# A change to a kernel

A Trainium2 kernel in raw Bass. Each change is traced through the code before it is run; then its result is given, and at the end why.

## The inputs

From the reference program:

~~~python
kernel_name = 'mk_conv_attn_hybrid_d2_conv_nchw96_f8f633'
~~~

The reference program's inputs, by name, type and shape:

~~~text
x: float32 [8, 96, 64, 64]
L0_conv_ln1_g: float32 [96]
L0_conv_ln1_b: float32 [96]
L0_conv_skip_scale: float32 [96]
L0_conv_ln2_g: float32 [96]
L0_conv_ln2_b: float32 [96]
L0_conv_skip_scale2: float32 [96]
L0_conv_in_proj_w: float32 [384, 96]
L0_conv_conv2d_w: float32 [192, 1, 3, 3]
L0_conv_conv2d_b: float32 [192]
L0_conv_x_proj_w: float32 [4, 38, 192]
L0_conv_dt_projs_w: float32 [4, 192, 6]
L0_conv_dt_projs_b: float32 [4, 192]
L0_conv_A_logs: float32 [768, 16]
L0_conv_Ds: float32 [768]
L0_conv_out_norm_g: float32 [192]
L0_conv_out_norm_b: float32 [192]
L0_conv_out_proj_w: float32 [96, 192]
L0_conv_cab_w1: float32 [32, 96, 3, 3]
L0_conv_cab_b1: float32 [32]
L0_conv_cab_w2: float32 [96, 32, 3, 3]
L0_conv_cab_b2: float32 [96]
L0_conv_ca_w1: float32 [3, 96, 1, 1]
L0_conv_ca_b1: float32 [3]
L0_conv_ca_w2: float32 [96, 3, 1, 1]
L0_conv_ca_b2: float32 [96]
L1_attn_Wqkv: float32 [96, 288]
L1_attn_bqkv: float32 [288]
L1_attn_Wff: float32 [96, 96]
L1_attn_bff: float32 [96]
L1_ffn_W1: float32 [384, 96]
L1_ffn_b1: float32 [384]
L1_ffn_W2: float32 [96, 384]
L1_ffn_b2: float32 [96]
~~~

## The kernel

This version passes the check below. Parts that the changes do not touch are left out, as marked.

~~~python
import concourse.bass as bass
import numpy as np
from concourse import mybir
from contextlib import ExitStack
F32 = mybir.dt.float32
BF16 = mybir.dt.bfloat16
F16 = mybir.dt.float16
F8 = mybir.dt.float8e5
ALU = mybir.AluOpType
ACT = mybir.ActivationFunctionType
AX_X = mybir.AxisListType.X
NB, C, H, W = 8, 96, 64, 64
L = H * W
DI = 2 * C
DA = 128
DR = DI - DA
NS = 16
RANK = 6
XR3 = 3 * (RANK + 2 * NS)
NDIR = 4
DT0, C_ROW, XROWS = 2 * NS, 4 * NS, 6 * NS
PIECE = DT0 + 2 * RANK
LATE = 16
GROUPS = 32
HEADS = 6
HD = C // HEADS
HID = 4 * C
MT = HID // 128
SQ3 = 3
EPS = 1e-5
CH = 512
NCH = L // CH
RPC = CH // W
SC = 1024
NSC = L // SC
PAD = W + 2
PE_TAPS = 5
HH = H // 2
POOL_ROWS = HH // 4
OWN_ROWS = HH // 4
SLOTS = 2
CREDIT = 4
RING = 7
CRING = 4
BRING = 1
SUMS_AT = ((11,), (12,), (13,), (14,), (15,), (), (0,), (1,), (2,), (3,), (4,), (5,), (6, 7), (8,), (9,), (10,))
OWN_FROM = 6
B_AHEAD = 4
POOLED = (3, 7, 11, 15)
TURNED = slice(1, 16, 4)
# ... lines 51 to 57 stand in the diff
GN_AT = 17
FIRST = 2
STORES = 4
LN_EXP_SET, SOFTPLUS_SET = 6, 24
def column_map():
    at, cols = 0, {}
    for name, shape in (
        ("conv_b", (2,)), ("conv_wr", (9,)), ("dt_b", (6,)), ("ln1", (2,)), ("on", (2, 2)),
        ("w_out", (2, C)), ("skip", (1,)), ("ln2", (2,)), ("cab1_b", (1,)), ("cab2_b", (1,)), ("skip2", (1,)), ("ca1", (SQ3,)), ("ca1_b", (1,)),
        ("ca2", (C,)), ("ca2_b", (1,)), ("wq_t", (C + 1,)), ("w_kv", (2 * C,)), ("w_ff", (C,)),
        ("bff_row", (C,)), ("b1", (MT,)), ("b2", (1,)),
        ("ident", (128,)), ("ones_c", (C,)), ("ones_di", (128,)), ("block3", (C,)), ("groups", (GROUPS,)),
        ("minus_ab", (2,)), ("heads", (C,)), ("shifts", (C,)), ("eps", (1,)), ("one", (1,)),
    ):
        cols[name] = (at, shape)
        at += int(np.prod(shape))
    return cols, at
def phase_columns():
    at, cols = 0, {}
    for name, shape in (("w_in", (512,)), ("w_x3", (NDIR, 3, XR3)), ("cab1", (3, C)), ("cab2", (3, C))):
        cols[name] = (at, shape)
        at += int(np.prod(shape))
    return cols, at
def setup_columns():
    at, cols = 0, {}
    for name, shape in (("conv_w", (9,)), ("a_log", (6, NS)), ("ds", (2, NDIR)), ("dt_w", (8, 128)), ("sel", (2, NS)), ("w1_t", (HID,)), ("w2_t", (MT, C))):
        cols[name] = (at, shape)
        at += int(np.prod(shape))
    return cols, at
def build(nc, x, weights, phase_weights, setup_weights, out, gate_dram, gn_dram):
    bc_dram = nc.dram_tensor("bc", (NDIR, 2, NS, L), F32, kind="Internal").ap()
    cols, n_cols = column_map()
    pcols, n_pcols = phase_columns()
    x3_col, post_col = pcols["w_x3"][0], pcols["cab1"][0]
    scols, n_scols = setup_columns()
    place = [(nc.sbuf_base + 31) // 32 * 32]
    def put(name, shape, dt):
        size = int(np.prod(shape[1:])) * (4 if dt == F32 else 2 if dt in (BF16, F16) else 1)
        t = nc.alloc_sbuf_tensor_at(name, shape, dt, offset=place[0])
        place[0] += (size + 31) // 32 * 32
# ... lines 98 to 126 left out
    def col(name, p=128, i=None):
        first, shape = cols[name]
        ap = wt[0:p, first:first + int(np.prod(shape))]
        if len(shape) == 2:
            ap = ap.rearrange("p (a b) -> p a b", a=shape[0])
        if len(shape) == 3:
            ap = ap.rearrange("p (a b c) -> p a b c", a=shape[0], b=shape[1])
        return ap if i is None else ap[:, i:i + 1]
# ... lines 135 to 182 left out
    delta, du, decay, state, c_sb, b_sb, dbu = (scan_buf(n, r) for n, r in (
        ("delta", 2), ("du", 2), ("decay", 2), ("state", RING), ("c_sb", CRING), ("b_sb", BRING), ("dbu", BRING)))
# ... lines 185 to 188 left out
    rs = big("rs", 3 * KB16)
    gate_a2 = big("gate_a2", B0)
    gate_r2 = big("gate_r2", B1, DR)
    gn_2 = big("gn_2", B2, C)
    x1 = big("x1", KB16, C)
    cen2 = big("cen2", 2 * KB16, C)
    sq2 = big("sq2", 3 * KB16, C)
    rs2 = big("rs2", 0, C)
    cpad = at("cpad", [C, H + 2, W], F32, B0)
    hs = at("hs", [C, H + 2, W], F32, B1)
    cb = big("cb", 2 * KB16, C)
    side = big("side", B2, C)
    x_nat2 = big("x_nat2", C0 + 512 + 4096, C)
    small = at("small", [128, 128], F32, C0)
    post_w = at("post_w", [128, n_pcols - post_col], F32, C0 + 512 + 20480)
    x2 = x1
    cen3 = big("cen3", 3 * KB16, C)
    sq3 = big("sq3", 0, C)
    rs3 = big("rs3", 5 * KB16, C)
    tn = big("tn", 4 * KB16, C + 1)
    kv = at("kv", [128, GROUPS, 2 * C], F32, B0)
    kv_m = at("kv_m", [C, C], F32, B2)
    m_sb = at("m_sb", [C, C], F32, B2 + 512)
    f_sb = at("f_sb", [C + 1, C], F32, B2 + 1024)
    x3 = big("x3", 2 * KB16, C)
    KB1 = CH * 2
    h16 = at("h16", [128, 2, MT, CH], F16, B0)
    h16b = at("h16b", [128, 2, MT, CH], F16, B0 + 6 * KB1)
    h8 = at("h8", [128, 2, MT, CH], F8, B0 + 12 * KB1)
    y16 = at("y16", [C, 2, CH], F16, B0 + 15 * KB1)
    y16b = at("y16b", [C, 2, CH], F16, B0 + 17 * KB1)
    q1 = at("q1", [C, 2, CH], F8, B0 + 19 * KB1)
    setup = at("setup", [128, n_scols], F32, 0)
    dt_r = at("dt_r", [XR3, 8, 128], F32, KB16)
    w_x3_sb = at("w_x3_sb", [128, post_col - x3_col], F32, 2 * KB16)
    w_x3_up = at("w_x3_up", [128, post_col - x3_col], F32, 3 * KB16)
    with ExitStack() as ctx:
        ps2 = [ctx.enter_context(nc.psum_tensor(f"ps{i}", [128, SC], F32)) for i in range(4)]
        ps = [[t[:, s * CH:(s + 1) * CH] for s in range(SLOTS)] for t in ps2]
        setup_names = """w_loaded setup_act setup_dve setup_pool""".split()
# ... lines 229 to 235 stand in the diff
        yr_copied on_mean_mm on_centered on_squared on_var_mm on_log on_rsqrt on_unit sq_added gated
        out_mm x1_ready ln2_mean_mm ln2_centered ln2_squared ln2_var_mm ln2_log ln2_rsqrt ln2_unit
        cpad_zero ln2_ready hs_zero cab1_mm sides_out side_mm gelu_out cab2_mm cb_out pooled
        pool_mm pool_mean ca1_mm ca1_out ca2_mm ca_ready x_back x1_skipped x2_ready t1_mean_mm t1_centered t1_squared
        t1_var_mm t1_log t1_rsqrt tn_ready tn_one kv_mm kv_copied kvt_mm kvt_out m_mm m_out f_mm f_out
        attn_mm x3_ready t2_mean_mm t2_centered t2_squared t2_var_mm t2_log t2_rsqrt q1_ready h_mm
        h_half h_biased h_quant y_mm y_half y_biased y_ready stored last_stored""".split()
        names = setup_names + prep_names + post_names
        S = {n: ctx.enter_context(nc.semaphore(n)) for n in names}
        xv = x.rearrange("b c h w -> b c (h w)")
        xt = x.rearrange("b c h w -> b (c h w)").rearrange("b (g p c) -> (b g) p c", p=128, c=C)
        ov = out.rearrange("b c h w -> b c (h w)")
        def load_nat(sp, b, nat_in):
            sp.dma_start(x_nat[:, :], xv[b]).then_inc(nat_in, 16)
        def load_tok(sp, b, tok_in):
            for g in range(GROUPS):
                sp.dma_start(x_tok[:, g, :], xt[b * GROUPS + g]).then_inc(tok_in, 16)
        def tables(act, which):
            act.add_instruction(mybir.InstLoadActFuncSet(name=nc.get_next_instruction_name(),
                                                         act_func_set_id=which, ins=[], outs=[]))
        def ln_exp_tables(act):
            tables(act, LN_EXP_SET)
        gn_bank = ps[3][1]
        def group_stats(dve):
            for j in range(NCH):
                group_part(dve, j)
            group_moments(dve)
        def group_part(dve, j):
            dve.bn_stats(gn_work[:, 8 * j:8 * j + 6], x_nat[:, j * CH:(j + 1) * CH]).then_inc(S["gn_stats"], 1)
        def group_moments(dve):
            dve.wait_ge(S["gn_stats"], NCH)
            stats = gn_work[:, 0:64].rearrange("p (j s) -> p j s", s=8)[:, :, 0:6]
            dve.bn_aggr(gn_work[:, 64:66], stats).then_inc(S["gn_dve"], 1)
        def group_mean(pe):
            pe.wait_ge(S["gn_dve"], 1)
            pe.matmul(gn_bank[0:C, 0:1], col("block3", C), gn_work[:, 64:65], start=True, stop=True)\
              .then_inc(S["mean_mm"], 1)
        def group_second(dve):
            dve.wait_ge(S["mean_mm"], 1)
# ... lines 275 to 277 left out
            dve.scalar_tensor_tensor(gn_work[:, 67:68], gn_work[:, 66:67], gn_work[:, 66:67], gn_work[:, 65:66],
                                     ALU.mult, ALU.add).then_inc(S["gn_dve"], 1)
# ... lines 280 to 287 left out
        def group_root(act):
            act.wait_ge(S["gn_mm"], 1)
            act.activation(gn_scale[:, :], gn_bank[0:C, 64:96], ACT.Ln, bias=col("eps", C)).then_inc(S["gn_act"], 1)
            act.wait_ge(S["gn_act"], 1)
            act.activation(gn_scale[:, :], gn_scale[:, :], ACT.Exp, scale=-0.5).then_inc(S["gn_act"], 1)
        def group_shift(dve):
            dve.wait_ge(S["gn_act"], 2)
            dve.scalar_tensor_tensor(gn_shift[:, :], gn_bank[0:C, 32:64], -1.0, gn_scale[:, :], ALU.mult, ALU.mult)\
               .then_inc(S["scales_ready"], 1)
        with nc.Block() as block:
# ... lines 298 to 313 left out
            def _(dve):
# ... lines 315 to 335 left out
                for i in range(2):
                    nc.vector.tensor_scalar(d_diag[:, i, :], col("ident"), d_sum[:, i:i + 1], None, ALU.mult)
# ... lines 338 to 345 left out
                nc.vector.tensor_scalar(a_neg[:, :, :], a_neg[:, :, :], -1.0, None, ALU.mult)
# ... lines 347 to 396 left out
        def ln_root(act, j, bank, var_mm, root, logged, done, p=C):
            act.wait_ge(var_mm, j + 1)
            act.activation(root[:, sl(j)], bank[0:p, :], ACT.Ln, bias=col("eps", p)).then_inc(logged, 1)
            act.wait_ge(logged, j + 1)
            act.activation(root[:, sl(j)], root[:, sl(j)], ACT.Exp, scale=-0.5).then_inc(done, 1)
        def ln_unit(dve, j, cen, root, rooted, unit, done):
            dve.wait_ge(rooted, j + 1)
            dve.tensor_tensor(unit[0:C, sl(j)], cen[:, sl(j)], root[:, sl(j)], ALU.mult).then_inc(done, 1)
        def prep_a(img):
            bank = dict(zip(("turn0", "turn1", "mean", "za", "var", "halo", "xi", "mix"), sum(ps, [])))
            with nc.Block() as block:
# ... lines 408 to 416 left out
                def _(pool):
                    pool.memset(pad_a[:, :, :], 0.0).then_inc(S["pads_zero"], 1)
                    pool.memset(pad_r[:, :, :], 0.0).then_inc(S["pads_zero"], 1)
                    for t in range(PE_TAPS):
                        pool.tensor_tensor(conv_diag[:, t, :], col("ident"), conv_w[:, t:t + 1].broadcast_to([128, 128]),
                                           ALU.mult)
                @block.scalar
                def _(act):
                    ln_exp_tables(act)
                    def affine(j):
                        act.wait_ge(S["ln1_unit"], j + 1)
                        act.activation(cen1[:, sl(j)], cen1[:, sl(j)], ACT.Identity, bias=col("ln1", C, 1),
                                       scale=col("ln1", C, 0)).then_inc(S["ln1_ready"], 1)
                    def z_out(j):
                        act.wait_ge(S["za_mm"], j + 1)
                        act.copy(gate_a[:, sl(j)], bank["za"]).then_inc(S["za_out"], 1)
                        act.wait_ge(S["mix_mm"], j + 1)
                        p = slice(DR, 128) if j < NCH // 2 else slice(0, DR)
                        act.copy(gate_r[p, sl(j % (NCH // 2))], bank["mix"][p, :]).then_inc(S["zr_out"], 1)
# ... lines 436 to 440 left out
                def _(dve):
                    def normalise(j):
# ... lines 443 to 450 left out
                        dve.tensor_tensor(four(gn_t[:, sl(j)]), four(bank[f"turn{j % 2}"][0:C, :]), scale, ALU.mult)\
# ... lines 452 to 519 left out
        def prep_b():
# ... lines 521 to 524 left out
            with nc.Block() as block:
                @block.sync
                def _(sp):
# ... lines 528 to 535 left out
                    sp.dma_start(half_of[:, :, 0:HH], ur_cols[:, :, :]).then_inc(S["ur_in"], 16)
                    sp.dma_start(ur[0:DR, 0:L // 2], ur_rows[0:DR, :]).then_inc(S["ur_in"], 16)
                    sp.dma_start(ur[0:DR, L // 2:L], ur_rows[DR:128, :]).then_inc(S["ur_in"], 16)
                    sp.wait_ge(S["xp_hi"], NCH)
                    for g in range(2):
                        to_parts(sp, 0, 0, g, hi).then_inc(S["parts_in"], 16)
                        to_parts_dt(sp, 0, 0, g, hi).then_inc(S["parts_in"], 16)
                    sp.wait_ge(S["xp_out"], NCH)
                    for g in range(2):
                        for kind in range(2):
                            to_rows(sp, 0, 0, g, kind).then_inc(S["bc_stored"], 16)
                    sp.wait_ge(S["xp_mid"], NCH)
                    for g in range(2):
                        to_parts(sp, 0, 1, g, mid).then_inc(S["parts_in"], 16)
                        to_parts_dt(sp, 0, 1, g, mid).then_inc(S["parts_in"], 16)
                    sp.wait_ge(S["xp_low"], NCH)
                    for g in range(2):
                        to_parts(sp, 0, 2, g, low).then_inc(S["parts_in"], 16)
                        to_parts_dt(sp, 0, 2, g, low).then_inc(S["parts_in"], 16)
                    sp.wait_ge(S["xp_out"], NCH + NCH // 2)
                    for g in range(2):
                        for kind in range(2):
                            to_rows(sp, 1, 0, g, kind).then_inc(S["bc_stored"], 16)
                    sp.wait_ge(S["gates_stored"], 48)
                    sp.wait_ge(S["bc_stored"], 8 * 16)
                    sp.wait_ge(S["parts_in"], 12 * 16)
                @block.gpsimd
                def _(pool):
                    def tap_times(t):
                        tap = pad_r[:, t // 3:t // 3 + POOL_ROWS, t % 3:t % 3 + W]
                        pool.tensor_scalar(rc(conv_tap[:, t % 2, :] if t else conv_acc[:, 0:CH]), tap,
                                           col("conv_wr")[:, t:t + 1], None, ALU.mult).then_inc(S["conv_p"], 1)
# ... lines 568 to 577 left out
                    pool.wait_ge(S["ur_in"], 48)
                    pool.wait_ge(S["xp_mm"], NCH)
                    for k in (1, 3):
                        pool.memset(parts[0:6 * NS, k, :], 0.0).then_inc(S["parts_zero"], 1)
                @block.tensor
                def _(pe):
# ... lines 584 to 592 left out
                    def project_a(i):
                        o, j = divmod(i, NCH)
                        if i >= 2 * SLOTS:
                            pe.wait_ge(S["xp_rest"], i - 2 * SLOTS + 1)
                            pe.wait_ge(S["xp_out"], i - 2 * SLOTS + 1)
# ... lines 598 to 604 left out
                    def project_r(i):
                        o, j = divmod(i, NCH)
                        if i == NCH:
                            pe.wait_ge(S["ur_in"], 48)
# ... lines 609 to 612 left out
                        pe.matmul(xp_bank[i % (2 * SLOTS)], weight, src, start=False, stop=True)\
                          .then_inc(S["xp_mm"], 1)
# ... lines 615 to 624 left out
                def _(act):
                    def u_out(i):
                        act.wait_ge(S["conv_taps"], (9 - PE_TAPS) * (i + 1))
                        act.activation(ua[:, i * SC:(i + 1) * SC], conv_bank(i)[:, :], ACT.Silu,
                                       bias=col("conv_b", 128, 0)).then_inc(S["u_ready"], 1)
# ... lines 630 to 634 left out
                    def ur_out(src, first, count):
                        bias = col("conv_b", 128, 1)
                        act.activation(ur_rows[:, first * W:(first + count) * W], src, ACT.Silu, bias=bias)
                        turned = ur_cols[:, :, :].rearrange("p w h -> p h w")[:, first:first + count, :]
                        act.activation(turned, rc(src[0:DR, :]), ACT.Silu, bias=bias[0:DR, :])
                        here = ur[DR:128, :].rearrange("p (w h) -> p h w", h=H)[:, HH + first:HH + first + count, :]
                        return act.activation(here, rc(src[DR:128, :]), ACT.Silu, bias=bias[DR:128, :])
# ... lines 642 to 656 left out
                    def take(i):
# ... lines 658 to 660 left out
                        act.wait_ge(S["xp_mm"], i + 1)
                        act.copy(hi[o][:, sl(j)], xp_bank[i % (2 * SLOTS)][0:PIECE, :]).then_inc(S["xp_hi"], 1)
                        xf = xf_nat[:, sl(j)] if o == 0 else xf_col[j // 4][:, sl(j % 4)]
                        act.copy(xf, xp_bank[i % (2 * SLOTS)][0:XROWS, :]).then_inc(S["xp_out"], 1)
                    def middle(i):
                        o, j = divmod(i, NCH)
                        act.wait_ge(S["xp_rest"], i + 1)
                        act.copy(mid[o][:, sl(j)], rest[:, i % SLOTS, :]).then_inc(S["xp_mid"], 1)
# ... lines 669 to 674 left out
                def _(dve):
                    def r_tap(t, before=0):
# ... lines 677 to 682 left out
                        if t == 0:
                            dve.tensor_scalar(acc, tap, weight, None, ALU.mult).then_inc(S["conv_r"], 1)
                        else:
                            dve.wait_ge(S["conv_r"], before + t)
                            dve.scalar_tensor_tensor(acc, tap, weight, acc, ALU.mult, ALU.add)\
                               .then_inc(S["conv_r"], 1)
                    def a_taps(i):
                        acc = rc(conv_bank(i)[:, :])
                        for k, t in enumerate(range(PE_TAPS, 9)):
# ... lines 692 to 697 left out
                            dve.scalar_tensor_tensor(acc, tap, conv_w[:, t:t + 1], acc, ALU.mult, ALU.add)\
# ... lines 699 to 709 left out
                    def remainder(i):
                        o, j = divmod(i, NCH)
                        dve.wait_ge(S["xp_hi"], i + 1)
                        dve.wait_ge(S["xp_out"], i + 1)
                        if i >= SLOTS:
                            dve.wait_ge(S["xp_low"], i - SLOTS + 1)
                        dve.tensor_tensor(rest[:, i % SLOTS, :], xp_bank[i % (2 * SLOTS)][0:PIECE, :],
                                          hi[o][:, sl(j)], ALU.subtract).then_inc(S["xp_rest"], 1)
                    def lowest(i):
                        o, j = divmod(i, NCH)
                        dve.wait_ge(S["xp_mid"], i + 1)
                        dve.tensor_tensor(low[o][:, sl(j)], rest[:, i % SLOTS, :], mid[o][:, sl(j)], ALU.subtract)\
                           .then_inc(S["xp_low"], 1)
# ... lines 723 to 727 left out
        def scan():
            pb, pc, py = ps2[0:2], ps2[2], ps2[3]
# ... lines 730 to 737 left out
            def like(t, T):
                return t.rearrange("p (w h) -> p w h", h=H) if T % 3 == 1 else t
# ... lines 740 to 761 left out
            with nc.Block() as block:
                @block.sync
                def _(sp):
# ... lines 765 to 773 left out
                    def steps(T, c, previous, following):
                        g = c + T * NSC
                        at = chunk_at(T, c)
                        if T == 0 and following[0] == 1:
                            sp.wait_ge(S["bc_stored"], 12 * 16)
# ... lines 779 to 781 left out
                                late(2 * n + 1)
                            sp.wait_ge(S["weighted"], g * NS + n - CRING + 1 + CREDIT)
                            spread_row(T, at, 1, n, c_sb[:, n % CRING, :], f"c_in_{n % CRING}")
                            if n + B_AHEAD in POOLED:
                                spread_b(T, at, g, POOLED.index(n + B_AHEAD))
                            if n + B_AHEAD - NS in POOLED and following:
                                spread_b(following[0], chunk_at(*following), g + 1,
                                         POOLED.index(n + B_AHEAD - NS))
                    def late(i):
                        if i < 4:
                            to_rows(sp, 1, 1, i // 2, i % 2).then_inc(S["bc_stored"], 16)
                        else:
                            p = (i - 4) // 4
                            which = to_parts if i % 2 == 0 else to_parts_dt
                            which(sp, 1, p, i // 2 % 2, (hi, mid, low)[p]).then_inc(S["parts_in"], 16)
                    def spread_b(T, at, g, i):
                        sp.wait_ge(S["dbu_pooled"], g * NP + i - BRING + 1 + CREDIT)
                        spread_row(T, at, 0, POOLED[i], b_sb[:, i % BRING, :], f"b_in_{i % BRING}")
                    for i in range(sum(m < B_AHEAD for m in POOLED)):
                        spread_b(0, 0, 0, i)
                    each_chunk(steps)
                @block.tensor
                def _(pe):
                    pe.sem_inc(S["summed"], CREDIT)
                    def spread(T, at, bank, n):
                        first = (0, 128, 64)[T % 3]
                        own = slice(0, 3 * NS) if T == 0 else slice(0, XR3)
                        for q in range(2):
                            mm = pe.matmul(bank[:, q * CH:(q + 1) * CH], sel[own, n, first:first + 128],
                                           part_cols(at, 2 * (T // 3), q, own), start=True, stop=True)
                        return mm
                    def pre_dt(T, at):
                        ways = [(2 * (T // 3) + T % 3,) * 2] if T % 3 < 2 else \
                            [(2 * (T // 3) + h, 4 + 2 * (T // 3) + h) for h in range(2)]
                        own = slice(6 * NS, XR3) if T == 0 else slice(0, XR3)
                        for q in range(2):
                            for i, (k, w) in enumerate(ways):
                                for p in range(3):
                                    mm = pe.matmul(pc[:, q * CH:(q + 1) * CH], dt_w[own, p, w, :],
                                                   part_cols(at, k, q, own), start=(i == 0 and p == 0),
# ... lines 822 to 828 stand in the diff
                            block_cols = parts[own, 2 * (T // 3), span(at * SC + j * 128, 128)]
                            out_ = pc[:, 8 * j:8 * j + len(TURNS) * count].rearrange("p (i o) -> p i o", o=count)
                            mm = pe.matmul(out_, block_cols, sel[own, TURNED, first:first + 128 * count:128],
                                           start=True, stop=True)
                        mm.then_inc(S["bt_mm"], 1)
                    def turn_du(g):
                        pe.wait_ge(S["bt_out"], g + 1)
                        for j in range(BLOCKS):
                            mm = pe.transpose(pc[:, j * 128:(j + 1) * 128], du[:, g % 2, j * 128:(j + 1) * 128],
                                              col("ident"))
                        mm.then_inc(S["dut_mm"], 1)
                    def turn_back(g, n):
                        pe.wait_ge(S["dbut_made"], turns(g, n))
                        for j in range(BLOCKS):
                            mm = pe.transpose(pb[n % 2][:, j * 128:(j + 1) * 128], dbu_t[:, j, :], col("ident"))
                        mm.then_inc(S["turned"], 1)
                    def add_up(g, n):
                        if n == 0:
                            pe.wait_ge(S["y_taken"], g + CREDIT)
                        pe.wait_ge(S["weighted"], g * NS + n + 1 + CREDIT)
                        for q in range(2):
                            mm = pe.matmul(py[:, q * CH:(q + 1) * CH], col("ident"),
                                           state[:, slot(g, n), q * CH:(q + 1) * CH],
                                           start=(n == 0), stop=False)
                        mm.then_inc(S["summed"], 1)
                        if n == NS - 1:
                            add_y(g // NSC, chunk_at(g // NSC, g % NSC)).then_inc(S["y_summed"], 1)
                    def add_y(T, at):
                        old = (ua, None, ur, ya, None, yr)[T]
                        for q in range(2):
                            o = py[:, q * CH:(q + 1) * CH]
                            if T % 3 == 1:
                                by_col = ya[:, :].rearrange("p (h w) -> p w h", w=W)[:, rows(2 * at + q), :]
                                mm = pe.matmul(rc(o), col("ident"), by_col, start=False, stop=True)
                            else:
                                mm = pe.matmul(o, d_diag[:, T // 2, :] if T in (0, 2) else col("ident"),
                                               old[:, sl(2 * at + q)], start=False, stop=True)
                        return mm
                    def steps(T, c, previous, following):
                        g = c + T * NSC
                        at = chunk_at(T, c)
                        for n in range(NS):
                            if n not in POOLED:
                                pe.wait_ge(S["scanned"], g * NS + n - 1 + CREDIT)
                                if is_turned(g, n):
                                    turn_back(g, n)
                                else:
                                    spread(T, at, pb[n % 2], n).then_inc(S["b_mm"], 1)
                            for m in SUMS_AT[n]:
                                if n >= OWN_FROM:
                                    add_up(g, m)
                                elif previous:
                                    add_up(g - 1, m)
                            if n == PRE_AT and following:
                                next_at = chunk_at(*following)
                                pe.wait_ge(S["dut_out"], g + 1)
                                if g == NSC - 1:
                                    pe.wait_ge(S["parts_in"], 24 * 16)
                                pre_dt(following[0], next_at)
                            if n == BT_AT and following:
                                turn_b(following[0], chunk_at(*following), g + 1)
                            if n == DUT_AT and following:
                                turn_du(g + 1)
                    pre_dt(0, 0)
                    turn_b(0, 0, 0)
                    turn_du(0)
                    each_chunk(steps)
                    for n in range(SUMS_AT[0][0], NS):
                        add_up(6 * NSC - 1, n)
                @block.scalar
                def _(act):
                    for q in ("carried", "y_taken"):
                        act.sem_inc(S[q], CREDIT)
                    def take_y(T, at, g):
                        if g == 0:
                            act.wait_ge(S["parts_in"], 24 * 16)
                            act.wait_ge(S["bc_stored"], 12 * 16)
                        act.wait_ge(S["y_summed"], g + 1)
                        if T == 5:
                            act.copy(y5[0:DR, span(at * SC, SC)], py[0:DR, :])
                            by_row = y5[DR:128, :].rearrange("p (h w) -> p h w", w=W)
                            last = act.copy(by_row[:, :, span(at * (SC // H), SC // H)],
                                            py[DR:128, :].rearrange("p (w h) -> p h w", h=H))
                        else:
                            last = act.copy(chunk(yr if T == 2 else ya, T, at), like(py[:, :], T))
                        last.then_inc(S["y_taken"], 1)
                    def carry_on(T, g, n):
                        last = SC - 1 if T < 3 else 0
                        act.wait_ge(S["scanned"], g * NS + n + 1 + CREDIT)
                        act.copy(carry[:, n:n + 1], state[:, slot(g, n), last:last + 1]).then_inc(S["carried"], 1)
# ... lines 919 to 931 stand in the diff
                        act.copy(b_t[:, g % 2, :, 0:count],
                                 pc[:, 0:8 * BLOCKS].rearrange("p (j i) -> p j i", i=8)[:, :, 0:count])\
                           .then_inc(S["bt_out"], 1)
                    def du_out(g):
                        act.wait_ge(S["dut_mm"], g + 1)
                        if g > 0:
                            act.wait_ge(S["dbut_made"], turns(g - 1, NS - 1))
                        act.copy(du_t[:, :, :], pc[:, :].rearrange("p (j d) -> p j d", d=128))\
                           .then_inc(S["dut_out"], 1)
                    def times_b(T, g, n, half):
                        if half == 0:
                            act.wait_ge(S["bt_out"], g + 1)
                            act.wait_ge(S["dut_out"], g + 1)
                            if turns(g, n) > 1:
                                act.wait_ge(S["turned"], turns(g, n) - 1)
                        wide = 128 // len(orders(T))
                        for j in range(half * BLOCKS // 2, (half + 1) * BLOCKS // 2):
                            for o in range(len(orders(T))):
                                i = TURNS.index(n) * len(orders(T)) + o
                                last = act.activation(dbu_t[:, j, o * wide:(o + 1) * wide],
                                                      du_t[:, j, o * wide:(o + 1) * wide], ACT.Copy,
                                                      scale=b_t[:, g % 2, j, i:i + 1])
                        if half == 1:
                            last.then_inc(S["dbut_made"], 1)
                    def steps(T, c, previous, following):
# ... lines 957 to 963 stand in the diff
                            if n == Y_AT and previous:
                                take_y(previous[0], chunk_at(*previous), g - 1)
# ... lines 966 to 973 stand in the diff
                                    du_out(g + 1)
                                if n == NS - 1:
                                    times_b(following[0], g + 1, TURNS[0], 0)
                            if n == 0 and is_turned(g, TURNS[0]):
                                times_b(T, g, TURNS[0], 1)
                            for half in range(2):
                                if n + 2 - half in TURNS[1:]:
                                    times_b(T, g, n + 2 - half, half)
                            if n > 0:
                                carry_on(T, g, n - 1)
# ... lines 984 to 990 stand in the diff
                    carry_on(5, 6 * NSC - 1, NS - 1)
                    take_y(5, 0, 6 * NSC - 1)
                @block.vector
                def _(dve):
                    dve.sem_inc(S["scanned"], CREDIT)
                    def u_of(T, at):
                        return chunk(ur if T % 3 == 2 else ua, T, at)
                    def next_du(T, at, g):
                        dve.wait_ge(S["delta_made"], g + 1)
# ... lines 1000 to 1006 stand in the diff
                        after = (following[0], chunk_at(*following)) if following else None
                        way = slice(None, None, 1 if T < 3 else -1)
                        fresh = c == 0
                        for n in range(NS):
                            if n in POOLED:
                                dve.wait_ge(S["dbu_pooled"], g * NP + POOLED.index(n) + 1 + CREDIT)
                                rate, what = pb[n % 2][:, way], dbu[:, POOLED.index(n) % BRING, way]
                            elif is_turned(g, n):
                                dve.wait_ge(S["turned"], turns(g, n))
                                rate, what = decay[:, n % 2, way], pb[n % 2][:, way]
                            else:
                                dve.wait_ge(S["b_mm"], products(g, n))
                                if n == 0:
                                    dve.wait_ge(S["du_ready"], g + 1)
                                dve.tensor_tensor(pb[n % 2][:, :], pb[n % 2][:, :], du[:, g % 2, :], ALU.mult)\
                                   .then_inc(S["dbu_ready"], 1)
                                dve.wait_ge(S["dbu_ready"], products(g, n))
                                rate, what = decay[:, n % 2, way], pb[n % 2][:, way]
                            if n == DU_AT and after:
                                next_du(*after, g + 1)
                            dve.wait_ge(S["decayed"], g * NS + n + 1)
                            if g * NS + n >= RING:
                                dve.wait_ge(S["summed"], g * NS + n - RING + 1 + CREDIT)
                            if not fresh:
                                dve.wait_ge(S["carried"], (g - 1) * NS + n + 1 + CREDIT)
                            dve.tensor_tensor_scan(state[:, slot(g, n), way], rate, what,
# ... lines 1033 to 1039 stand in the diff
                    pool.sem_inc(S["weighted"], CREDIT)
                    pool.sem_inc(S["dbu_pooled"], CREDIT)
                    def times_b(T, c, i):
                        g = c + T * NSC
                        pool.wait_ge(S["du_ready"], g + 1)
                        pool.wait_ge(S[f"b_in_{i % BRING}"], b_landed(T, c, i))
                        last = POOLED[i - BRING] if i >= BRING else POOLED[i - BRING] - NS
                        pool.wait_ge(S["scanned"], g * NS + last + 1 + CREDIT)
                        pool.tensor_tensor(dbu[:, i % BRING, :], b_sb[:, i % BRING, :], du[:, g % 2, :], ALU.mult)\
                            .then_inc(S["dbu_pooled"], 1)
                    def steps(T, c, previous, following):
                        g = c + T * NSC
                        for n in range(NS):
                            if n + 2 in POOLED:
                                times_b(T, c, POOLED.index(n + 2))
                            pool.wait_ge(S["carried"], g * NS + n + 1 + CREDIT)
                            pool.wait_ge(S[f"c_in_{n % CRING}"], c_landed(T, c, n))
                            pool.tensor_tensor(state[:, slot(g, n), :], state[:, slot(g, n), :], c_sb[:, n % CRING, :],
                                               ALU.mult).then_inc(S["weighted"], 1)
                    each_chunk(steps)
        def post(img, b):
            bank = dict(zip(("yr0", "on_mean0", "on_var", "out", "ln2_mean", "ln2_var", "yr1", "on_mean1"),
                            sum(ps, [])))
            bank.update(cab1_0=ps[3][0], cab1_1=ps[3][1])
            bank.update(zip(("sum0", "sum1", "cab2_0", "cab2_1", "ca1", "ca2"), sum(ps, [])))
            bank.update(zip(("t1_mean", "t1_var", "kv0", "kv1", "kvt", "m", "f"), sum(ps, [])))
            bank.update(zip(("attn", "t2_mean", "t2_var", "y", "h0", "h1", "h2"), sum(ps, [])))
            with nc.Block() as block:
                @block.sync
                def _(sp):
                    for part, here in ((slice(0, FIRST * CH), "back_first"), (slice(FIRST * CH, L), "back_in")):
                        sp.dma_start(gate_a2[:, part], gate_dram[0:DA, part]).then_inc(S[here], 16)
                        sp.dma_start(gate_r2[:, part], gate_dram[DA:DI, part]).then_inc(S[here], 16)
                        sp.dma_start(gn_2[:, part], gn_dram[:, part]).then_inc(S[here], 16)
                    sp.dma_start(post_w[:, :], phase_weights[:, post_col:n_pcols]).then_inc(S["back_in"], 16)
                    sp.dma_start(x_nat2[:, :], img(xv)).then_inc(S["x_back"], 16)
                    for n in prep_names:
                        sp.sem_clear(S[n])
                    following = (b + 1) % NB
                    sp.wait_ge(S["x1_skipped"], NCH)
# ... lines 1080 to 1222 left out
                def _(act):
                    ln_exp_tables(act)
                    def yr_copy(j):
                        act.wait_ge(S["yr_mm"], j + 1)
                        act.copy(yrc[:, sl(j)], bank[f"yr{j % 2}"][0:DR, :]).then_inc(S["yr_copied"], 1)
# ... lines 1228 to 1231 left out
                    def ln2_affine(j):
                        act.wait_ge(S["ln2_unit"], j + 1)
                        act.activation(cpad[:, rows(j, 1), :], rc(cen2[:, sl(j)]), ACT.Identity,
                                       bias=col("ln2", C, 1), scale=col("ln2", C, 0)).then_inc(S["ln2_ready"], 1)
                    def gelu(j):
# ... lines 1237 to 1239 left out
                        for i in range(3):
                            dst, src = (slice(1, W), slice(0, W - 1)) if i == 0 else \
                                (slice(0, W), slice(0, W)) if i == 1 else (slice(0, W - 1), slice(1, W))
                            last = act.activation(hs[32 * i:32 * i + 32, rows(j, 1), dst],
                                                  rc(bank[f"sum{j % 2}"][32 * i:32 * i + 32, :])[:, :, src],
                                                  ACT.Gelu, bias=col("cab1_b")[32 * i:32 * i + 32, :])
                        last.then_inc(S["gelu_out"], 1)
                    def cab2_out(j):
                        act.wait_ge(S["cab2_mm"], j + 1)
                        act.activation(cb[:, sl(j)], bank[f"cab2_{j % 2}"][0:C, :], ACT.Identity,
                                       bias=col("cab2_b", C)).then_inc(S["cb_out"], 1)
                    def mean_out():
                        act.wait_ge(S["pool_mm"], 1)
                        act.activation(small[0:C, 19:20], bank["ca1"][0:C, 0:1], ACT.Identity,
                                       bias=col("cab2_b", C), scale=1.0 / L).then_inc(S["pool_mean"], 1)
                    def squeezed():
                        act.wait_ge(S["ca1_mm"], 1)
                        act.activation(small[0:SQ3, 30:31], bank["ca1"][0:SQ3, 8:9], ACT.Relu,
                                       bias=col("ca1_b", SQ3)).then_inc(S["ca1_out"], 1)
                    def excited():
                        act.wait_ge(S["ca2_mm"], 1)
                        act.activation(small[0:C, 31:32], bank["ca2"][0:C, 0:1], ACT.Sigmoid,
                                       bias=col("ca2_b", C)).then_inc(S["ca_ready"], 1)
                        ln_exp_tables(act)
                    def kv_copy(j):
                        for i in (2 * j, 2 * j + 1):
                            act.wait_ge(S["kv_mm"], i + 1)
                            act.copy(kv[:, 2 * i:2 * i + 2, :],
# ... lines 1268 to 1284 left out
                    act.copy(m_sb[:, :], bank["m"][0:C, 0:C]).then_inc(S["m_out"], 1)
                    def half(j):
                        if j >= 2:
                            act.wait_ge(S["h_biased"], j - 1)
                        for m in range(MT):
                            act.wait_ge(S["h_mm"], j * MT + m + 1)
                            act.copy(h16[:, j % 2, m, :], bank[f"h{m}"]).then_inc(S["h_half"], 1)
                    def y_half(j):
# ... lines 1293 to 1295 left out
                        act.copy(y16[:, j % 2, :], bank["y"][0:C, :]).then_inc(S["y_half"], 1)
# ... lines 1297 to 1320 left out
                def _(dve):
# ... lines 1322 to 1327 left out
                    def on_unit(j):
                        dve.wait_ge(S["on_rsqrt"], j + 1)
                        dve.scalar_tensor_tensor(ya[:, sl(j)], ya[:, sl(j)], col("on")[:, 0, 0:1], rs[:, sl(j)],
                                                 ALU.mult, ALU.mult).then_inc(S["on_unit"], 1)
                        dve.scalar_tensor_tensor(yrc[:, sl(j)], yrc[:, sl(j)], col("on", DR)[:, 1, 0:1],
                                                 rs[0:DR, sl(j)], ALU.mult, ALU.mult).then_inc(S["on_unit"], 1)
                    def gate(j):
# ... lines 1335 to 1339 left out
                        dve.scalar_tensor_tensor(ya[:, sl(j)], ya[:, sl(j)], col("on")[:, 0, 1:2], gate_a2[:, sl(j)],
                                                 ALU.add, ALU.mult)
                        dve.wait_ge(S["on_unit"], 2 * j + 2)
                        dve.scalar_tensor_tensor(yrc[:, sl(j)], yrc[:, sl(j)], col("on", DR)[:, 1, 1:2],
                                                 gate_r2[:, sl(j)], ALU.add, ALU.mult).then_inc(S["gated"], 1)
                    def skip(j):
                        dve.wait_ge(S["out_mm"], j + 1)
                        dve.scalar_tensor_tensor(x1[:, sl(j)], gn_2[:, sl(j)], col("skip", C), bank["out"][0:C, :],
                                                 ALU.mult, ALU.add).then_inc(S["x1_ready"], 1)
                    def skip2(j):
                        if j == 0:
                            dve.wait_ge(S["x_back"], 16)
                        dve.scalar_tensor_tensor(x1[:, sl(j)], x1[:, sl(j)], col("skip2", C), x_nat2[:, sl(j)],
                                                 ALU.mult, ALU.add).then_inc(S["x1_skipped"], 1)
# ... lines 1354 to 1383 left out
                    def weigh(j):
# ... lines 1385 to 1388 left out
                        dve.scalar_tensor_tensor(x1[:, sl(j)], cb[:, sl(j)], small[0:C, 31:32], x1[:, sl(j)],
                                                 ALU.mult, ALU.add).then_inc(S["x2_ready"], 1)
# ... lines 1391 to 1404 left out
                    dve.tensor_tensor(kv_m[:, :], bank["kvt"][0:C, 0:C], col("heads", C), ALU.mult)\
# ... lines 1406 to 1413 left out
                    def quantised_input(j):
# ... lines 1415 to 1417 left out
                        dve.tensor_tensor(q1[:, j % 2, :], cen3[:, sl(j)], rs3[:, sl(j)], ALU.mult,
# ... lines 1419 to 1450 left out
def pack(inputs):
# ... lines 1452 to 1482 left out
        T, TR = 3 * (k // 2) + k % 2, 3 * (k // 2) + 2
# ... lines 1484 to 1497 left out
    put("dt_b", b6)
# ... lines 1499 to 1561 left out
~~~

## The check

Each version is built for the chip and then run in the instruction-level simulator with its race detector on. The run must end, and the outputs must be finite and agree with the reference within bounds. A version can fail by a data race, a semaphore race, a deadlock, NaN or inf, wrong values, a read of memory that it has not written, or a refusal by the build. The simulator fills memory that was never written with NaN and refuses most reads of bytes that still belong to an earlier tile.

## Change 1, to the kernel above

~~~diff
--- before.py
+++ after.py
@@ -51,7 +51,7 @@
 TURNS = tuple(range(1, 16, 4))
 NP = len(POOLED)
 BLOCKS = 8
-PRE_AT, SOFTPLUS_AT, DU_AT, DELTA_AT = 1, 2, 5, 7
+PRE_AT, SOFTPLUS_AT, DU_AT = 1, 2, 5
 BT_AT, BT_OUT_AT, DUT_AT, DUT_OUT_AT = 8, 10, 11, 13
 Y_AT = 6
 CAB1_AT, SUM_AT, CAB2_AT, CA_AT, X2_AT = 8, 12, 18, 22, 25
@@ -229,7 +229,7 @@
         prep_names = """w_in_loaded x_turned gn_scaled gn_ready ln1_mean_mm ln1_centered ln1_squared ln1_var_mm ln1_log
         ln1_rsqrt ln1_unit ln1_ready pads_zero xi_mm xi_out mix_mm xr_out za_mm za_out zr_out halo_mm
         gn_stored gates_ready gates_stored conv_mm conv_taps u_ready conv_r conv_p conv_sum ur_ready
-        ur_in xp_mm xp_hi xp_out xp_rest xp_mid xp_low parts_zero bc_stored parts_in pre_mm delta_made delta_ready du_ready b_mm decayed dbu_ready
+        ur_in xp_mm xp_hi xp_out xp_rest xp_mid xp_low parts_zero bc_stored parts_in pre_mm delta_made du_ready b_mm decayed dbu_ready
         dbu_pooled scanned carried weighted summed y_summed y_taken c_in_0 c_in_1 c_in_2 c_in_3 b_in_0
         bt_mm bt_out dut_mm dut_out dbut_made turned""".split()
         post_names = """x_nat_in x_tok_in gn_stats gn_dve mean_mm gn_mm gn_act scales_ready back_first back_in yr_mm
@@ -822,7 +822,7 @@
                                                    stop=(i == len(ways) - 1 and p == 2))
                         mm.then_inc(S["pre_mm"], 1)
                     def turn_b(T, at, g):
-                        pe.wait_ge(S["delta_ready"], g + 1)
+                        pe.wait_ge(S["delta_made"], g + 1)
                         own = slice(0, 3 * NS) if T == 0 else slice(0, XR3)
                         first, count = orders(T)[0] * 128, len(orders(T))
                         for j in range(BLOCKS):
@@ -919,13 +919,12 @@
                     def softplus(T, g):
                         tables(act, SOFTPLUS_SET)
                         act.wait_ge(S["pre_mm"], g + 1)
-                        act.activation(pc[:, :], pc[:, :], ACT.Softplus, bias=col("dt_b", 128, T))\
+                        if g > 1:
+                            act.wait_ge(S["decayed"], (g - 1) * NS)
+                            act.wait_ge(S["du_ready"], g - 1)
+                        act.activation(delta[:, g % 2, :], pc[:, :], ACT.Softplus, bias=col("dt_b", 128, T))\
                            .then_inc(S["delta_made"], 1)
                         ln_exp_tables(act)
-                    def delta_out(g):
-                        act.wait_ge(S["du_ready"], g + 1)
-                        act.wait_ge(S["decayed"], max(g - 1, 0) * NS)
-                        act.copy(delta[:, g % 2, :], pc[:, :]).then_inc(S["delta_ready"], 1)
                     def b_out(T, g):
                         count = len(TURNS) * len(orders(T))
                         act.wait_ge(S["bt_mm"], g + 1)
@@ -957,7 +956,7 @@
                         g = c + T * NSC
                         for n in range(NS):
                             if n == 0:
-                                act.wait_ge(S["delta_ready"], g + 1)
+                                act.wait_ge(S["delta_made"], g + 1)
                             act.wait_ge(S["scanned"], g * NS + n - 1 + CREDIT)
                             act.activation(pb[n % 2][:, :] if n in POOLED else decay[:, n % 2, :], delta[:, g % 2, :],
                                            ACT.Exp, scale=a_neg[:, T, n:n + 1]).then_inc(S["decayed"], 1)
@@ -966,8 +965,6 @@
                             if following:
                                 if n == SOFTPLUS_AT:
                                     softplus(following[0], g + 1)
-                                if n == DELTA_AT:
-                                    delta_out(g + 1)
                                 if n == BT_OUT_AT:
                                     b_out(following[0], g + 1)
                                 if n == DUT_OUT_AT:
@@ -984,7 +981,6 @@
                             elif previous:
                                 carry_on(previous[0], g - 1, NS - 1)
                     softplus(0, 0)
-                    delta_out(0)
                     b_out(0, 0)
                     du_out(0)
                     each_chunk(steps)
@@ -1000,7 +996,7 @@
                         dve.wait_ge(S["dbu_pooled"], (g - 1) * NP + CREDIT)
                         if g > 1:
                             dve.wait_ge(S["dut_mm"], g - 1)
-                        dve.tensor_tensor(like(du[:, g % 2, :], T), like(pc[:, :], T), u_of(T, at), ALU.mult)\
+                        dve.tensor_tensor(like(du[:, g % 2, :], T), like(delta[:, g % 2, :], T), u_of(T, at), ALU.mult)\
                            .then_inc(S["du_ready"], 1)
                     def steps(T, c, previous, following):
                         g = c + T * NSC
@@ -1033,7 +1029,7 @@
                                                    0.0 if fresh else carry[:, n:n + 1], ALU.mult, ALU.add)\
                                .then_inc(S["scanned"], 1)
                     dve.wait_ge(S["delta_made"], 1)
-                    dve.tensor_tensor(du[:, 0, :], pc[:, :], u_of(0, 0), ALU.mult).then_inc(S["du_ready"], 1)
+                    dve.tensor_tensor(du[:, 0, :], delta[:, 0, :], u_of(0, 0), ALU.mult).then_inc(S["du_ready"], 1)
                     each_chunk(steps)
                 @block.gpsimd
                 def _(pool):
~~~

### Trace

1. The diff, hunk by hunk.
 - Constants: `DELTA_AT` goes, while `PRE_AT, SOFTPLUS_AT, DU_AT` stay 1, 2, 5.
 - Names: semaphore `delta_ready` goes.
 - PE `turn_b`: its wait moves from `delta_ready` to `delta_made`, both at g + 1.
 - ACT `softplus`: the output moves from `pc` (PSUM, in place) to `delta[:, g % 2, :]` (SBUF). For g > 1 it gains waits on `decayed` and `du_ready`.
 - ACT `delta_out`: removed, with its waits on `du_ready` at g + 1 and `decayed` at max(g - 1, 0) * NS.
 - ACT `steps`: at n = 0 the wait becomes `delta_made`.
 - ACT: the two calls of `delta_out` go, at n = 7 and in the prologue.
 - DVE `next_du` and the first `du`: they read `delta` in place of `pc`.

2. Operands. The softplus reads PSUM and writes SBUF, which ScalarE may do. The DVE product now has two SBUF inputs, `delta` and `u_of`, and both are full-height operands in the first call, `u_of(0, 0)` being a chunk of `ua`. The body of `scan_buf`, which allocates `delta`, is left out, but the removed copy already wrote `delta[:, g % 2, :]` from `pc[:, :]` at the same shape. Legal as printed.

3. Is a slot of `delta` overwritten too early? For g = 2, called at n = 2 of chunk 1, slot 0 held chunk 0. Its readers are the 16 exponentials of chunk 0 and the first `du` product. The new waits are `decayed` >= 16 and `du_ready` >= 1, and both are exactly those readers. For g = 47 the slot held chunk 45: `decayed` >= 46 * 16 = 736 covers the exponentials of chunks 0 to 45, and `du_ready` >= 46 covers `du` of chunk 45. For g = 0 and 1 there is no earlier chunk. `if g > 1:` with its two waits closes the reuse hazard.

4. Can these waits hang? ACT in chunk 1 at n = 2 has already issued all of chunk 0's exponentials, and `du_ready` 1 comes from the first DVE product, which needs only `delta_made` 1. In general each awaited count belongs to chunk g - 2 while ACT stands in chunk g - 1. No cycle appears.

5. Slot 1 is now written at n = 2 of chunk 0, where it was written at n = 7. Could the slot share bytes with sources of the late DMAs on the sync queue? The placement lines are left out. The removed copy had no wait on `parts_in` or `bc_stored`. Nothing printed makes this a fault.

6. `pc` bank order. Per chunk: `pre_dt` writes, softplus reads, `turn_b` writes, `b_out` reads, `turn_du` writes, `du_out` reads. `turn_b` waits `delta_made` at g + 1, which the softplus raises on completion. DVE no longer reads `pc`, so no DVE read is left to order. `turn_du` waits `bt_out`, and the next `pre_dt` waits `dut_out` at g + 1. The bank itself stays ordered.

7. The removed waits. `delta_out` held `act.wait_ge(S["du_ready"], g + 1)`. Who depended on that? The old chain was `du_ready` -> `delta_ready` -> `turn_b` -> `bt_mm` -> `b_out` -> `bt_out` -> `turn_du`. It ended at a PE read of `du[:, g % 2, j * 128:(j + 1) * 128]`. The function `turn_du` itself has a single wait, `pe.wait_ge(S["bt_out"], g + 1)`. The question is whether anything still orders that read behind the DVE write of `du`.

8. Steady state, `turn_du(g + 1)` at n = 11 of chunk g. The nearest PE wait is at n = 10, which is not in `POOLED`: `scanned` >= g * 16 + 9 + 4, so with the credit of 4 the scans n = 0 to 8 of chunk g are complete. DVE issues `next_du(*after, g + 1)` at n = 5, ahead of scan 5. The Trainium skill describes VectorE's queue as strict FIFO with each op starting once the pipe of the one before has drained, and scans 5 to 8 follow the product. The trailing scans therefore cover it, indirectly.

9. Prologue, `turn_du(0)`. The PE sequence is `pre_dt(0, 0)`, `turn_b(0, 0, 0)`, `turn_du(0)`, then `each_chunk`. No `scanned` wait precedes. PE waits here are `delta_made` >= 1 and `bt_out` >= 1.
 - ACT: `softplus(0, 0)` raises `delta_made` to 1. The g > 1 waits are skipped. `b_out(0, 0)` waits only `bt_mm` >= 1, copies, and raises `bt_out` to 1.
 - DVE: `dve.wait_ge(S["delta_made"], 1)`, then the product into `du[:, 0, :]`, raising `du_ready` to 1.
 - So after `delta_made` = 1 two branches run apart: DVE writes `du` slot 0, and PE and ACT go through `bt_mm` and `bt_out` to the transposes that read `du` slot 0. Nothing on the second branch waits for `du_ready`, `scanned` or `dbu_ready`.

10. Could a hidden line close it? The bodies of `turn_b`, `turn_du`, `softplus` and `b_out` are printed in full across the listing and the diff, and so are both prologues. The Block's start comes before both branches and cannot order them. The Trainium skill says engines run in parallel unless a semaphore stands between them. The table load and copy on ACT may make the DVE product finish first in time, but that is timing, not an order.

11. Other readers of `du`: GpSimd `times_b` waits `du_ready` at g + 1, and the DVE product at n = 0 waits it too. The write of `du` slot g % 2 still waits `dut_mm` at g - 1 and `dbu_pooled`. The exponentials read `delta` after `delta_made`. These hold.

12. Weighing. The slot reuse of `delta`, the bank order of `pc` and the progress of all engines hold. One ordering was lost with `delta_out`: the PE transposes of `du[:, 0, :]` in the prologue are unordered with the DVE product that writes those bytes, on every schedule. Wrong values or unwritten bytes would follow only if the timing went badly, so the race detector should meet it first. The forecast is a data race on `du`.

Verdict before the run: it fails with a data race (chance of passing: 5 in 100).

### Result

The version failed with a data race.

~~~text
RaceCondition: Single-core race (core 0)
READ(du_102) without proper synchronization with prior op WRITE(du_102) which is DVE instruction #180, but this READ is only synchronized with DVE instructions through #179.
Prior Instruction I-8998 : DVE TensorTensor wait:S[delta_made]>=1 out=[dt.float32@du_102_set:[[2048, 128], [1, 1024]]] in=[dt.float32@delta_101_set:[[2048, 128], [1, 1024]], dt.float32@ua_82_set:[[4096, 128], [1, 1024]]] op=AluOpType.mult  update:S[du_ready]++1
Current Instruction I-2432 :  PE Matmult wait:S[bt_out]>=1 out=[dt.float32@ps2_set:[[1024, 128], [1, 128]]] in=[dt.float32@wt_49_set+807:[[1483, 128], [1, 128]], dt.float32@du_102_set:[[2048, 128], [1, 128]]] start_tensor_calc=True stop_tensor_calc=True is_transpose=True tile_size=(128, 128) tile_position=(0, 0) 
~~~

## Trying a fix

Step 9 found it: DVE #180 is the prologue product, `I-8998`, writing `du_102`; `I-2432` is the transpose in `turn_du(0)`, which waits only `bt_out` >= 1 and is ordered through #179. Removing `delta_out` set it off. `turn_du` must wait for `du_ready` itself.

~~~diff
--- before.py
+++ after.py
@@ -833,4 +833,5 @@
                         mm.then_inc(S["bt_mm"], 1)
                     def turn_du(g):
+                        pe.wait_ge(S["du_ready"], g + 1)
                         pe.wait_ge(S["bt_out"], g + 1)
                         for j in range(BLOCKS):
~~~

`du_ready` reaches g + 1 when the product for chunk g completes, so the wait orders both the prologue and the later transposes. It closes no cycle: that product is issued at n = 5 of the chunk before, ahead of the PE's n = 11, and awaits older transposes only. The `pc` and `delta` hand-overs stay as traced. The remaining risk is a second race over left-out placement, from `delta` slot 1 being written earlier. Chance of passing: 91 in 100.

The patched version passed the check.

The run bears out the cause: with `du_ready` awaited in `turn_du` the check passes; the patched version was not run on a chip. The patch cures the fault and keeps the deleted copy stage out. The forecast's "awaits older transposes only" is false: `next_du` also waits `delta_made` and `dbu_pooled`; no cycle follows.

## Why change 1 failed

The deciding rule, from the Trainium skill's big picture, is that engines run in parallel and order only through semaphores. Before the change, the wait in `delta_out` carried the product's completion through `delta_ready` to the transposes. A chip is exposed too: nothing in the failing version stops PE from reading `du` early. Whether its timing would actually lose the race is not run.

The trace in hindsight. The forecast before the first run was right. Step 9 decided it; step 7 led to it, and step 10 ruled out a hidden wait.

Step 3 is false in "For g = 47": `L` = 4096 and `SC` = 1024 give `NSC` = 4, so the last g is 6 * 4 - 1 = 23. Its waits are `decayed` >= 22 * 16 = 352 and `du_ready` >= 22, covering chunks up to 21. The conclusion holds.

Step 8 overstates the skill in "each op starting once the pipe of the one before has drained": the Trainium skill says a next op that is not held starts earlier, and that the drain is not a data-visibility fence. Its steady-state cover therefore rests on the completion of later scans, not on a wait for the product; the patched version waits there too. Step 8 is also false in "The nearest PE wait is at n = 10": at n = 11, ahead of `turn_du`, `add_up(g, 5)` waits `weighted`, which stands behind scan 5 through `carried`. The `scanned` count it gives is right.

Step 5 rested on left-out placement lines; the passing run of the patched version shows no fault there in the simulator.

To carry over. When a change deletes a stage or a wait between engines, list each wait that went with it and check, the prologue included, that every later access which it ordered is still ordered by some chain of waits, direct or through other engines.
